# A change to a kernel

A Trainium2 kernel in raw Bass. Each change is traced through the code before it is run; then its result is given, and at the end why.

## The inputs

From the reference program:

~~~python
kernel_name = 'mk_decoder_postln_d1_seqx_r4_1db7b8'
~~~

The reference program's inputs, by name, type and shape:

~~~text
x: float32 [8, 512, 256]
ctx_1024: float32 [8, 512, 256]
L0_attn_Wq: float32 [256, 256]
L0_attn_Wkv: float32 [256, 512]
L0_attn_q_g: float32 [16]
L0_attn_q_b: float32 [16]
L0_attn_k_g: float32 [16]
L0_attn_k_b: float32 [16]
L0_attn_Wwin: float32 [256, 32]
L0_attn_bwin: float32 [32]
L0_attn_Wout: float32 [256, 256]
L0_ffn_router_w: float32 [8, 256]
L0_ffn_expert_w1: float32 [8, 1024, 256]
L0_ffn_expert_w2: float32 [8, 256, 1024]
~~~

## The kernel

This version passes the check below. Parts that the changes do not touch are left out, as marked.

~~~python
from contextlib import ExitStack
import concourse.bass as bass
from concourse import mybir
F32 = mybir.dt.float32
I32 = mybir.dt.int32
U32 = mybir.dt.uint32
BF16 = mybir.dt.bfloat16
F16 = mybir.dt.float16
ALU = mybir.AluOpType
ACT = mybir.ActivationFunctionType
AX = mybir.AxisListType
P = 128
B, L, E = 8, 512, 256
T = B * L
C = E // P
H, D = 16, 16
K = 17
R = K // 2
CHUNK = T // P
ROWS = CHUNK + 2 * R
GROUPS = 4
GROUP = CHUNK // GROUPS
# ... lines 23 to 28 stand in the diff
SCALE = D ** -0.5
PENALTY = 1e4
W0 = (K + 1) // 2
LANES = D + 1
QK = K * H * LANES
ORDER = tuple(range(CHUNK - GROUP, CHUNK)) + tuple(range(CHUNK - GROUP))
X_QUAD = 4
K_PIECE = 2
K_PIECES = GROUP // K_PIECE
QT = L // P
TILES = T // P
GROUPS3 = TILES // QT
MASKED = 1e10
LOW = 10824
N_EXP, TOP, F = 8, 2, 1024
FB = F // P
EW = C * F
HALF = EW // 2
# ... lines 47 to 97 left out
def decoder_layer(nc, x, x_steps, ctx, ctx_t, Wq, Wkv, q_g, q_b, k_g, k_b, Wwin, bwin, Wout,
                  router_t, w1_t, w2_t, shape_consts, out):
    stack = ExitStack()
    with stack:
        def sb(name, shape, dt=F32):
            return stack.enter_context(nc.sbuf_tensor(name, shape, dt))
        def sem(name):
            return stack.enter_context(nc.semaphore(name))
# ... lines 106 to 109 left out
        arena = sb("arena", [P, LOW + (CHUNK + 2 * ROWS) * E])
# ... lines 111 to 123 left out
        def next_low(phase, *shape):
            start = low_used.get(phase, 0)
            n = 1
            for m in shape:
                n *= m
            low_used[phase] = start + n
            assert start + n <= LOW, (phase, start + n)
            return carve(low, start, *shape)
# ... lines 132 to 134 left out
        ones_pp = ones_col[:, :].to_broadcast([P, P])
# ... lines 136 to 212 left out
        bias3 = next_low("end", GROUPS3, QT)
        q_all = carve(big, 0, CHUNK, E)
        k_all = carve(big, CHUNK * E, ROWS, E)
        v_all = carve(big, (CHUNK + ROWS) * E, ROWS, E)
        qk_prod = carve(mid, 0, K, H, LANES)
        av_prod = [carve(mid, QK, W0, E), carve(mid, QK + W0 * E, K - W0, E)]
        av_last = [carve(mid, 0, W0, E), carve(mid, W0 * E, K - W0, E)]
        x_step = carve(mid, 0, 2, X_QUAD, C, P)
        act_qk = carve(mid, QK, 2, 2 * E)
        cen_qk = carve(mid, QK + 4 * E, 2, 2 * E)
        sq_qk = carve(mid, QK + 8 * E, 2, 2 * E)
        head_r = carve(mid, QK + 12 * E, GROUP, 2 * H)
        gate = next_low("window", CHUNK, H, R + 1)
        gains = next_low("window", 2, D)
        win_bias = next_low("window", 2 * H)
# ... lines 228 to 234 stand in the diff
        mean1 = next_low("window", CHUNK)
        rstd1 = next_low("window", CHUNK)
        score = next_low("window", 2, K * H)
        prob = next_low("window", 2, K * H)
        peak = next_low("window", 2, H)
        total = next_low("window", 2, H)
        inv_total = next_low("window", 2, H)
        win = carve(low, low_used["window"], CHUNK, 2 * H)
        w_piece = next_low("window", 2, PIECE)
        w_squares = next_low("window", 2, PIECES)
        w_sum = next_low("window", 2)
        w_in = carve(low, low_used["window"], C, QKVW)
        mixed_t = next_low("window", 2, C, P)
        tanh_y = next_low("window", 2, E)
        x_res = next_low("window", 2, E)
        y_sb = next_low("window", 2, E)
        psum = stack.enter_context(nc.psum_tensor("psum", [P, 8, 512], F32))
        q_psum = psum[:, 2:4, 0:E]
        raw = psum[:, 6, 0:K * H]
        last_inv = psum[:, 6, K * H:K * H + H]
        squares_beside = psum[:, 7, 0:E]
# ... lines 256 to 262 stand in the diff
        win_sig = psum[:, 7, 0:CHUNK // 2 * 2 * H].rearrange("p (n x) -> p n x", x=2 * H)
        count_psum = psum[:, 4, 0:P]
        count_and_gap = sem("count_and_gap")
        weights_loaded = sem("weights_loaded")
        fills_made = sem("fills_made")
        halo_zeroed = sem("halo_zeroed")
        w_in_loaded = sem("w_in_loaded")
        gains_loaded = sem("gains_loaded")
        x_first_loaded = sem("x_first_loaded")
# ... lines 272 to 278 stand in the diff
        centred = sem("centred")
        squared = sem("squared")
        var_done = sem("var_done")
        halo_loaded = sem("halo_loaded")
        sig_done = sem("sig_done")
        gained = sem("gained")
        var_eps = sem("var_eps")
        root_done = sem("root_done")
        gate_done = sem("gate_done")
        rstd_heads = sem("rstd_heads")
        q_scaled = sem("q_scaled")
        newton_step = sem("newton_step")
        k_scaled = sem("k_scaled")
        k_ready = sem("k_ready")
        q_ready = sem("q_ready")
        width_done = sem("width_done")
        gate_arg = sem("gate_arg")
# ... lines 296 to 356 left out
        w_piece_loaded = sem("w_piece_loaded")
# ... lines 358 to 404 left out
        def _(sp):
# ... lines 406 to 428 left out
            sp.dma_start(router_w[:, :, :], router_t.rearrange("(c p) n -> p c n", p=P)).then_inc(weights_loaded, 16)
            for m in range(2, 6):
                load_x_steps(m)
            def load_halos(kv):
                for left in (True, False):
                    if kv is k_all:
                        sp.wait_ge(k_ready, K_PIECES * (1 if left else 2))
                    for b in range(B):
                        a, z = b * PER, (b + 1) * PER
                        if left:
                            sp.dma_start(kv[a + 1:z, 0:R, :], kv[a:z - 1, CHUNK:CHUNK + R, :]).then_inc(halo_loaded, 16)
                        else:
                            sp.dma_start(kv[a:z - 1, R + CHUNK:ROWS, :], kv[a + 1:z, R:2 * R, :]).then_inc(halo_loaded, 16)
            sp.wait_ge(halo_zeroed, 4)
            sp.wait_ge(silu_done, 2 * GROUP)
            load_halos(v_all)
            for m in range(6, CHUNK // X_QUAD):
                load_x_steps(m)
            load_halos(k_all)
            sp.wait_ge(sig_done, 2)
            def load_x_res(t, u, i):
                if past(t, 1):
                    sp.wait_ge(w_squared, 2 * t)
                for k, w in enumerate((w1_t, w2_t)):
                    parts = w.rearrange("e r c -> (e r c)").rearrange("(n p x) -> n p x", p=P, x=PIECE)
                    sp.dma_start(w_piece[:, k, :], parts[bass.ds(t, 1)].rearrange("a p x -> p (a x)")).then_inc(w_piece_loaded, 16)
                if past(t, 2):
                    sp.wait_ge(res_summed, t - 1)
                sp.dma_start(x_res[:, u, :], x_chunk[:, bass.ds(t, 1), :].rearrange("p a e -> p (a e)")).then_inc(x_res_loaded[u], 16)
            steps(sp, CHUNK, load_x_res)
            for a, z in PARTS:
                sp.wait_ge(x1_ready, min(z, CHUNK - LAG))
                if z > CHUNK - LAG:
                    sp.wait_ge(x1_last, z - (CHUNK - LAG))
                sp.dma_start(x1_chunk[:, a:z, :], q_all[:, a:z, :]).then_inc(x1_stored, 16)
            def load_sequence(b, u, i):
                if past(b, 2):
                    sp.wait_ge(sum2_done, QT * (b - 1))
# ... lines 467 to 506 left out
        def _(pe):
# ... lines 508 to 544 left out
            def turn_last_sum():
                pe.wait_ge(mixed_copied, CHUNK - 2)
                pe.wait_ge(last_av_ready, 2 + LAST_SUMS)
                for c in range(C):
                    last = nc.tensor.matmul(psum[:, 1, c * P:(c + 1) * P], av_last[0][:, 0, c * P:(c + 1) * P], ident,
                                            start=(c == 0), stop=(c == C - 1), skip_group_check=True)
                last.then_inc(av_used, 2)
            def project_out(t, u):
                pe.wait_ge(mixed_copied, t + 1)
                if past(t, 2):
                    pe.wait_ge(y_parts, t - 1)
                    pe.wait_ge(res_kept, t - 1)
                for c in range(C):
                    last = nc.tensor.matmul(psum[:, 4 + u, 0:E], mixed_t[:, u, c, :], w_out[:, c, :],
                                            start=(c == 0), stop=(c == C - 1))
                last.then_inc(y_done, 1)
# ... lines 561 to 569 stand in the diff
                nc.tensor.matmul(res_psum[:, u, :], ident, x_res[:, u, :], start=True, stop=False, skip_group_check=True)
                nc.tensor.matmul(res_psum[:, u, :], ident, tanh_y[:, u, :], start=False, stop=True,
                                 skip_group_check=True).then_inc(res_summed, 1)
            steps(pe, CHUNK - 2, mix, 4)
            sum_window(CHUNK - 2, 0, 0)
            add_x(CHUNK - 3, 1, CHUNK // 2 - 2)
            sum_window(CHUNK - 2, 0, 1)
            turn_last_sum()
            project_out(CHUNK - 2, 0)
            project_out(CHUNK - 1, 1)
            add_x(CHUNK - 2, 0, CHUNK // 2 - 1)
            add_x(CHUNK - 1, 1, CHUNK // 2 - 1)
            pe.wait_ge(y_parts, CHUNK)
            pe.wait_ge(w_summed, 1)
            nc.tensor.matmul(psum[:, 0, 0:2], ones_pp, w_sum[:, :], start=True, stop=True).then_inc(w_total, 1)
            def transpose_x1(u, c):
# ... lines 586 to 745 left out
        def _(act):
# ... lines 747 to 751 left out
            def silu(n, u):
                act.wait_ge(qkv_done, n + 1)
                if n >= 2:
                    act.wait_ge(centred, n - 1)
                nc.scalar.activation(act_qk[:, u, :], psum[:, u, :], ACT.Silu)
                nc.scalar.activation(v_all[:, ORDER[n] + R, :], psum[:, 2 + u, 0:E], ACT.Silu)
                nc.scalar.activation(win[:, n, :], psum[:, 2 + u, E:E + 2 * H], ACT.Copy).then_inc(silu_done, 1)
            def head_roots(j):
                act.wait_ge(var_eps, j + 1)
                nc.scalar.activation(head_root[j], head_var[j], ACT.Sqrt).then_inc(root_done, 1)
            def half_of(k):
                return slice(k * CHUNK // 2, (k + 1) * CHUNK // 2)
            def win_silus(k):
                act.wait_ge(win_biased, k + 1)
                nc.scalar.activation(win[:, half_of(k), :], win[:, half_of(k), :], ACT.Silu).then_inc(win_silu, 1)
# ... lines 767 to 774 stand in the diff
                if n:
                    square(n - 1, (n - 1) % 2)
                if n % GROUP == 1 and n > GROUP:
                    head_roots(n // GROUP - 1)
                if n == 2 * GROUP + 2:
# ... lines 780 to 785 stand in the diff
                    act.wait_ge(y_done, t - 1)
                nc.scalar.activation(mixed_t[:, u], psum[:, u:u + 1, 0:C * P].rearrange("p a (c n) -> p (a c) n", n=P),
                                     ACT.Copy).then_inc(mixed_copied, 1)
            def parts_of_y(t, u):
                act.wait_ge(y_done, t + 1)
                if past(t, 2):
                    act.wait_ge(res_summed, t - 1)
                nc.scalar.activation(tanh_y[:, u, :], psum[:, 4 + u, 0:E], ACT.Tanh, scale=0.5).then_inc(tanh_done, 1)
                nc.scalar.activation(y_sb[:, u, :], psum[:, 4 + u, 0:E], ACT.Copy)
                act.wait_ge(tanh_done, t + 1)
                nc.scalar.activation(tanh_y[:, u, :], tanh_y[:, u, :], ACT.Copy, scale=0.5, bias=0.5).then_inc(y_parts, 1)
            def mixed_out(t, u):
                copy_mixed(t, u)
                parts_of_y(t, u)
            def copy_queries(t, u):
                if past(t, 2):
# ... lines 802 to 804 left out
                nc.scalar.activation(q_psum[:, u:u + 1, :], row(q_all, t), ACT.Copy).then_inc(q_beside, 1)
            def lay_penalties(t, gate_at):
                if past(t, 1):
                    act.wait_ge(qk_summed, t)
                gates = row(gate, t + gate_at).rearrange("p a h r -> p r (a h)")
                lane = qk_prod[:, :, :, D]
                nc.scalar.activation(lane[:, R:, :], gates, ACT.Copy, scale=-PENALTY / SCALE).then_inc(penalties_laid, 1)
                nc.scalar.activation(lane[:, R - 1::-1, :], gates[:, 1:, :], ACT.Copy,
                                     scale=-PENALTY / SCALE).then_inc(penalties_laid, 1)
            def window(t, u, i, gate_at, more=True):
                act.wait_ge(score_ready, t + 1)
                nc.scalar.activation(score[:, u, :], score[:, u, :], ACT.Exp, scale=SCALE).then_inc(exp_done, 1)
# ... lines 817 to 836 left out
            def keep(t, u):
                act.wait_ge(res_summed, t + 1)
                nc.scalar.activation(row(q_all, t), res_psum[:, u:u + 1, :], ACT.Copy,
                                     accum_out=res_sum[:, bass.ds(t, 1)]).then_inc(res_kept, 1)
            def take_mean(t):
                act.wait_ge(res_kept, t + 1)
                nc.scalar.activation(neg_mean[:, bass.ds(t, 1)], res_sum[:, bass.ds(t, 1)], ACT.Copy,
                                     scale=-1.0 / E).then_inc(res_mean_made, 1)
            def take_spread(t):
                act.wait_ge(res_mean_made, t + 1)
                if past(t, 1):
                    act.wait_ge(res_squared, t)
                nc.scalar.activation(squares_beside, q_all[:, bass.ds(t, 1), :].rearrange("p a e -> p (a e)"), ACT.Square,
                                     bias=neg_mean[:, bass.ds(t, 1)],
                                     accum_out=res_spread[:, bass.ds(t, 1)]).then_inc(res_squared, 1)
            def norm1(t):
                if not isinstance(t, int) or t % GROUP == 0:
                    act.wait_ge(norm1_shift, t // GROUP + 1)
                nc.scalar.activation(row(q_all, t), row(q_all, t), ACT.Identity, bias=mean1[:, bass.ds(t, 1)],
                                     scale=rstd1[:, bass.ds(t, 1)]).then_inc(x1_ready, 1)
            act.wait_ge(silu_done, CHUNK)
            act.wait_ge(q_ready, 2 * order_of_group(0) + 2)
            for t in range(2):
                copy_queries(t, t)
            square(CHUNK - 1, 1)
            win_silus(1)
# ... lines 863 to 870 stand in the diff
            steps(act, LAG, lambda t, u, i: window(t, u, i, GROUP), LAG)
            steps(act, turn - 2, lambda t, u, i: window(t, u, i, GROUP), LAG, LAG)
            window(turn - 2, 0, turn // 2 - 1, GROUP)
            window(turn - 1, 1, turn // 2 - 1, GROUP - CHUNK)
            steps(act, CHUNK - 2, lambda t, u, i: window(t, u, i, GROUP - CHUNK), turn, turn)
            for t in range(CHUNK - 2, CHUNK):
                window(t, t % 2, t // 2, GROUP - CHUNK, more=False)
            take_mean(CHUNK - 4)
            take_spread(CHUNK - 4)
            keep(CHUNK - 3, 1)
            take_mean(CHUNK - 3)
            take_spread(CHUNK - 3)
            copy_mixed(CHUNK - 2, 0)
            copy_mixed(CHUNK - 1, 1)
            parts_of_y(CHUNK - 2, 0)
            parts_of_y(CHUNK - 1, 1)
# ... lines 887 to 890 left out
            def copy_x1t(b):
                for c in range(C):
# ... lines 893 to 895 left out
                    nc.scalar.activation(x1_t[:, c, :], psum[:, 4 + c, :], ACT.Copy).then_inc(tok_copied, 1)
            def attend(b, u, i, more=True):
                if past(b, 1):
                    high_parts(b - 1, 0)
                def exp(t):
# ... lines 901 to 905 left out
                    nc.scalar.activation(probs[:, t % 2, 0:(t + 1) * P], psum[:, t, 0:(t + 1) * P], ACT.Exp,
                                         bias=bias2[:, u, t:t + 1], scale=1.0 / E ** 0.5,
                                         accum_out=row_sum[:, u, t:t + 1]).then_inc(exp2_done, 1)
                def copy(t):
# ... lines 910 to 916 left out
                    nc.scalar.activation(probs_t[:, t % 2, 0:t + 1, :], psum[:, 4 + t % 2, 0:(t + 1) * P].rearrange(
                        "p (k n) -> p k n", n=P), ACT.Copy).then_inc(pt_copied, 1)
# ... lines 919 to 935 left out
            def high_part(e, k, half):
# ... lines 937 to 940 left out
                part = slice(half * HALF, (half + 1) * HALF)
                nc.scalar.activation(w_high[:, bass.ds(e, 1), k, part], w_f32[:, bass.ds(e, 1), k, part],
                                     ACT.Copy, scale=w_scale[:, k:k + 1]).then_inc(w_high_made, 1)
# ... lines 944 to 946 left out
            def keep_x2(b, u):
                act.wait_ge(normed2, QT * (b + 1))
                nc.scalar.activation(x2[:, bass.ds(QT * b, QT), :], x1_n[:, u], ACT.Copy).then_inc(x2_ready, QT)
            def x2_transposed(b):
                act.wait_ge(x2t_done, b + 1)
                nc.scalar.activation(x2_t[:, :, :], psum[:, 6:8, :], ACT.Copy).then_inc(x2t_copied, 1)
# ... lines 953 to 957 left out
            for t in range(QT):
                act.wait_ge(tile_turned, t + 1)
                nc.scalar.activation(x2_t[:, :, t * P:(t + 1) * P], psum[:, t, 0:C * P].rearrange("p (c n) -> p c n", n=P),
                                     ACT.Copy).then_inc(tile_copied, 1)
# ... lines 962 to 964 left out
            nc.scalar.activation(count_psum, consts[:, AT_COUNT:AT_COUNT + P], ACT.Copy).then_inc(count_and_gap, 1)
# ... lines 966 to 968 left out
            def lot(s, v, i):
                u = v % 2
                act.wait_ge(rows_t_done, s + 1)
                nc.scalar.activation(rows_hi[:, u, :], psum[:, u, 0:E], ACT.Copy, scale=2.0 ** X_BITS).then_inc(rows_high, 1)
# ... lines 973 to 976 left out
            def result_beside(s, v, i):
# ... lines 978 to 982 left out
                nc.scalar.activation(y_side[:, u, :], psum[:, 6 + u, E:2 * E], ACT.Identity,
                                     scale=gate_col[:, v, :]).then_inc(y_beside, 1)
            def gelu(s, u):
# ... lines 986 to 988 left out
                nc.scalar.activation(hid[:, u, :].rearrange("p (h f) -> p h f", h=2), psum[:, 2 + 2 * u:4 + 2 * u, :], ACT.Gelu,
                                     scale=up_scale).then_inc(gelu_done, 1)
            act.wait_ge(routing_products, 2)
            nc.scalar.activation(gates_t[0:TOP * TILES, :], psum[0:TOP * TILES, 3, 0:P], ACT.Copy).then_inc(gates_copied, 1)
            for i in range(TOP * TILES // PART):
                act.wait_ge(slot_tiles, i + 1)
                nc.scalar.activation(is_slot[:, i * PART:(i + 1) * PART, SLOTS:], is_slot[:, i * PART:(i + 1) * PART, SLOTS:],
                                     ACT.Copy, scale=consts[:, AT_ROW:AT_ROW + 1]).then_inc(slots_marked, 1)
# ... lines 997 to 1004 left out
            def norm3(g):
                act.wait_ge(shift3_made, g + 1)
                for t in range(QT if g < GROUPS3 - 1 else QT // 2):
                    nc.scalar.activation(sum3[:, g, t, :], sum3[:, g, t, :], ACT.Identity, bias=bias3[:, g, t:t + 1],
                                         scale=rstd3[:, g, t:t + 1]).then_inc(out_ready, 1)
# ... lines 1010 to 1012 left out
        def _(pool):
            def done(ins, signal, count):
                ins.then_inc(signal, 1)
                pool.wait_ge(signal, count)
            nc.gpsimd.memset(ones_col[:, :], 1.0).then_inc(fills_made, 1)
            nc.gpsimd.memset(v_all[:, 0:R, :], 0.0).then_inc(halo_zeroed, 1)
            nc.gpsimd.memset(v_all[:, R + CHUNK:ROWS, :], 0.0).then_inc(halo_zeroed, 1)
            nc.gpsimd.memset(minus_half[:, :], -0.5).then_inc(fills_made, 1)
            pool.wait_ge(fills_made, 2)
            def gain_qk(n, u):
                pool.wait_ge(centred, n + 1)
                at, apart = ORDER[n] * E, (CHUNK + R) * E
                both = big[:, at:at + 2 * apart].rearrange("p (m x) -> p m x", x=apart)[:, :, 0:E]
                nc.gpsimd.tensor_tensor(both.rearrange("p m (h d) -> p m h d", d=D),
                                        cen_qk[:, u, :].rearrange("p (m h d) -> p m h d", m=2, d=D),
                                        gains.unsqueeze(2).to_broadcast([P, 2, H, D]), ALU.mult).then_inc(gained, 1)
# ... lines 1029 to 1031 left out
            def scale_queries(j, half):
                pool.wait_ge(gained, GROUP * (j + 1))
                pool.wait_ge(rstd_heads, j + 1)
                part = queries_of(j, half).rearrange("p s (h d) -> p s h d", d=D)
                rstd = query_rstd[:, j % 2, half * GROUP // 2:(half + 1) * GROUP // 2, :]
                nc.gpsimd.tensor_tensor(part, part, rstd.unsqueeze(3).to_broadcast([P, GROUP // 2, H, D]),
                                        ALU.mult).then_inc(q_scaled, 1)
            def shift_queries(j, half):
                pool.wait_ge(q_scaled, 2 * j + half + 1)
                part = queries_of(j, half).rearrange("p s (h d) -> p (s h) d", d=D)
                nc.gpsimd.tensor_tensor(part, part, biases[:, 0:1, :].to_broadcast([P, GROUP // 2 * H, D]),
                                        ALU.add).then_inc(q_ready, 1)
            pool.wait_ge(gains_loaded, 16 * 5)
            def finish_queries(n):
                j, at = (n - 4) // GROUP - 1, (n - 4) % GROUP
                if j >= 0 and at % 4 == 0:
# ... lines 1048 to 1056 stand in the diff
                                             score[:, u, :].rearrange("p (h w) -> p h w", w=K),
                                             inv_total[:, u, :].unsqueeze(2).to_broadcast([P, H, K]), ALU.mult), prob_made, t + 1)
                for half, (a, n) in enumerate(((0, W0), (W0, K - W0))):
                    if past(t, 1):
                        pool.wait_ge(av_used, 2 * t + half - 1)
                    values = v_all[:, bass.ds(t + a, n), :].rearrange("p w (h d) -> p w h d", d=D)
                    weights = prob[:, u, :].rearrange("p (h w) -> p w h", w=K)[:, a:a + n, :].unsqueeze(3)
                    weights = weights.to_broadcast([P, n, H, D])
                    nc.gpsimd.tensor_tensor(av_prod[half][:, :, :].rearrange("p w (h d) -> p w h d", d=D),
                                            values, weights, ALU.mult).then_inc(av_ready, 1)
            def silu_y(t, u):
                pool.wait_ge(y_parts, t + 1)
                nc.gpsimd.tensor_tensor(tanh_y[:, u, :], tanh_y[:, u, :], y_sb[:, u, :], ALU.mult).then_inc(silu_y_made, 1)
            def window(t, u, i):
                pool.wait_ge(peak_found, t + 1)
                scores = score[:, u, :].rearrange("p (h w) -> p h w", w=K)
                nc.gpsimd.tensor_tensor(scores, scores, peak[:, u, :].unsqueeze(2).to_broadcast([P, H, K]),
                                        ALU.subtract).then_inc(score_ready, 1)
# ... lines 1075 to 1084 left out
            def norm_part(k):
# ... lines 1086 to 1088 left out
                nc.gpsimd.tensor_scalar(rstd, res_spread[:, a:z], 1.0 / E, EPS, ALU.mult, ALU.add).then_inc(norm1_step, 1)
# ... lines 1090 to 1093 left out
            for k in range(3):
                steps(pool, PARTS[k][1] + 4, window, 6, PARTS[k - 1][1] + 4 if k else 0)
                norm_part(k)
            steps(pool, CHUNK, window, 6, PARTS[2][1] + 4)
# ... lines 1098 to 1103 left out
            for i in range(TOP * TILES // PART):
                pool.wait_ge(slot_hits, i + 1)
                pairs = slice(i * PART, (i + 1) * PART)
                nc.gpsimd.tensor_tensor(is_slot[:, pairs, 0:SLOTS], is_slot[:, pairs, SLOTS:],
                                        consts[:, AT_TILE + i * PART:AT_TILE + (i + 1) * PART].unsqueeze(2)
                                        .to_broadcast([P, PART, SLOTS]), ALU.mult).then_inc(slot_tiles, 1)
# ... lines 1110 to 1125 left out
            def send(s, v):
# ... lines 1127 to 1129 left out
                nc.gpsimd.indirect_dma_start(sum_dram, bass.IndirectOffsetOnAxis(slot_dst[:, s:s + 1], 0), y_rows[:, v, :], None,
                                             compute_op=ALU.add).then_inc(y_added, 16)
# ... lines 1132 to 1141 left out
        def _(dve):
            def done(ins, signal, count):
                ins.then_inc(signal, 1)
                dve.wait_ge(signal, count)
            def variance(n, u):
                dve.wait_ge(squared, n + 1).then_inc(dve_waited, 1)
                nc.vector.tensor_reduce(head_var[n // GROUP][:, n % GROUP, :], sq_qk[:, u, :].rearrange("p (x d) -> p x d", d=D),
                                        op=ALU.add, axis=AX.X).then_inc(var_done, 1)
            def centre(n, u):
                dve.wait_ge(silu_done, n + 1)
                heads = act_qk[:, u, :].rearrange("p (x d) -> p x d", d=D)
                done(nc.vector.tensor_reduce(head_sum[:, u, :], heads, op=ALU.add, axis=AX.X), head_mean_summed, n + 1)
                if n >= 2:
                    dve.wait_ge(gained, n - 1)
                nc.vector.scalar_tensor_tensor(cen_qk[:, u, :].rearrange("p (x d) -> p x d", d=D),
                                               head_sum[:, u, :].unsqueeze(2).to_broadcast([P, 2 * H, D]), -1.0 / D, heads,
                                               ALU.mult, ALU.add).then_inc(centred, 1)
            def add_eps(j):
                dve.wait_ge(var_done, (j + 1) * GROUP)
                nc.vector.tensor_scalar(head_var[j], head_var[j], 1.0 / D, EPS, ALU.mult, ALU.add).then_inc(var_eps, 1)
# ... lines 1162 to 1167 left out
            def newton_end(j):
# ... lines 1169 to 1171 left out
                nc.vector.tensor_scalar(var, var, -0.5, 1.5, ALU.mult, ALU.add).then_inc(newton_step, 1)
            def rstd_of_heads(j):
                var = head_var[j]
                dve.wait_ge(newton_step, 4 * j + 4)
                if j >= 2:
                    dve.wait_ge(q_scaled, 2 * j - 2)
                nc.vector.tensor_tensor(query_rstd[:, j % 2], var[:, :, 0:H], head_r[:, :, 0:H], ALU.mult).then_inc(rstd_heads, 1)
                nc.vector.tensor_tensor(key_rstd, var[:, :, H:2 * H], head_r[:, :, H:2 * H], ALU.mult).then_inc(k_scaled, 1)
            def scale_keys(j, piece):
                if piece == 0:
                    dve.wait_ge(k_scaled, j + 1)
                    dve.wait_ge(gained, GROUP * (j + 1))
                n = K_PIECE * piece
                first = R + ORDER[GROUP * j + n]
                keys = k_all[:, first:first + K_PIECE, :].rearrange("p s (h d) -> p s h d", d=D)
                nc.vector.tensor_tensor(keys, keys, key_rstd[:, n:n + K_PIECE, :].unsqueeze(3).to_broadcast([P, K_PIECE, H, D]),
                                        ALU.mult).then_inc(k_ready, 1)
            def add_win_bias(k):
                half = slice(k * CHUNK // 2, (k + 1) * CHUNK // 2)
# ... lines 1191 to 1212 stand in the diff
                pads = k_all[:, rows_at:rows_at + R, :].rearrange("p r (h d) -> p (r h) d", d=D)
                nc.vector.tensor_scalar(pads, biases[:, 1:2, :].to_broadcast([P, R * H, D]), -1.0, None,
                                        ALU.mult).then_inc(halo_zeroed, 1)
            dve.wait_ge(win_bias_beside, 1)
            for n in range(CHUNK):
                centre(n, n % 2)
                if n:
                    variance(n - 1, (n - 1) % 2)
                j, at = n // GROUP - 1, n % GROUP
                if j >= 1 and at == 0:
                    scale_keys(j - 1, K_PIECES - 1)
                if j >= 0:
                    if at == 0:
                        add_eps(j)
                    if at == 2:
                        newton_begin(j)
                    if at == 3:
                        newton_end(j)
                    if at == 4:
                        rstd_of_heads(j)
                    if at >= 5:
# ... lines 1234 to 1244 stand in the diff
                variance(CHUNK - 1, 1)
                add_eps(GROUPS - 1)
            def last_gates():
# ... lines 1248 to 1256 stand in the diff
                if past(t, 2):
                    dve.wait_ge(prob_made, t - 1)
                nc.vector.tensor_reduce(score[:, u, :].rearrange("p (h w) -> p w h", w=K), qk_prod, op=ALU.add,
                                        axis=AX.X).then_inc(qk_summed, 1)
            def window(t, u, i):
                dve.wait_ge(q_beside, t + 1)
                queries = q_psum[:, u:u + 1, :].to_broadcast([P, K, E])
                nc.vector.tensor_tensor(qk_prod[:, :, :, 0:D], queries.rearrange("p w (h d) -> p w h d", d=D),
                                        k_all[:, bass.ds(t, K), :].rearrange("p w (h d) -> p w h d", d=D),
                                        ALU.mult).then_inc(qk_multiplied, 1)
                if isinstance(t, int) and t == 0:
                    last_heads()
                if past(t, 1):
                    sum_up(t - 1, 1 - u)
                if not (isinstance(t, int) and t == 0):
# ... lines 1272 to 1282 left out
            def sum_up(t, u):
                dve.wait_ge(exp_done, t + 1)
                nc.vector.tensor_reduce(total[:, u, :], score[:, u, :].rearrange("p (h w) -> p h w", w=K), op=ALU.add,
# ... lines 1286 to 1292 left out
            for g in range(GROUPS):
                if g == 1:
                    dve.wait_ge(k_ready, K_PIECES * GROUPS)
                steps(dve, (g + 1) * GROUP, window, 8, g * GROUP, 4)
# ... lines 1297 to 1299 left out
            done(nc.vector.tensor_tensor(raw.rearrange("p (h w) -> p h w", w=K), score[:, 1, :].rearrange("p (h w) -> p h w", w=K),
                                         last_inv.unsqueeze(2).to_broadcast([P, H, K]), ALU.mult), last_prob, 2)
            for half, (a, n) in enumerate(((0, W0), (W0, K - W0))):
                values = v_all[:, CHUNK - 1 + a:CHUNK - 1 + a + n, :].rearrange("p w (h d) -> p w h d", d=D)
                weights = raw.rearrange("p (h w) -> p w h", w=K)[:, a:a + n, :].unsqueeze(3).to_broadcast([P, n, H, D])
                nc.vector.tensor_tensor(av_last[half].rearrange("p w (h d) -> p w h d", d=D), values, weights,
                                        ALU.mult).then_inc(last_av_ready, 1)
            def add_rows(into, rows, signal, count):
                done(nc.vector.tensor_tensor(into, into, rows, ALU.add), signal, count)
# ... lines 1309 to 1315 left out
            def norm_rows(part):
                a, z = PARTS[part]
                dve.wait_ge(norm1_shift, part + 1)
                for t in range(max(a, CHUNK - LAG), z):
                    nc.vector.tensor_scalar(q_all[:, t, :], q_all[:, t, :], rstd1[:, t:t + 1], mean1[:, t:t + 1], ALU.mult,
                                            ALU.add).then_inc(x1_last, 1)
# ... lines 1322 to 1324 left out
            nc.vector.tensor_reduce(w_sum[:, :], w_squares[:, :, :], op=ALU.add, axis=AX.X).then_inc(w_summed, 1)
# ... lines 1326 to 1329 left out
            done(nc.vector.tensor_scalar(w_exp, w_exp, F32_BIAS + 2, None, ALU.add), w_exps, 3)
            done(nc.vector.tensor_scalar(w_exp, w_exp, 1, None, ALU.logical_shift_right), w_exps, 4)
            hid_bits = TOP_BITS - (E.bit_length() - 1) // 2
            for col, k, sign, add in ((0, 0, -1, 2 * F32_BIAS + TOP_BITS), (1, 1, -1, 2 * F32_BIAS + TOP_BITS),
                                      (2, 0, 1, -X_BITS - TOP_BITS), (3, 0, -1, 2 * F32_BIAS + hid_bits),
                                      (4, 0, 1, -hid_bits), (5, 1, 1, -TOP_BITS)):
                nc.vector.tensor_scalar(scale_bits[:, col:col + 1], w_exp[:, k:k + 1], sign, add, ALU.mult, ALU.add).then_inc(w_exps, 1)
            dve.wait_ge(w_exps, 10)
            nc.vector.tensor_scalar(scale_bits[:, 0:6], scale_bits[:, 0:6], F32_MANT, None, ALU.logical_shift_left).then_inc(w_scaled, 1)
            def attend(b, u, i, more=True):
                def mask(t):
                    dve.wait_ge(s_done, QT * b + t + 1)
                    diag = psum[:, t, t * P:(t + 1) * P]
                    nc.vector.tensor_tensor(diag, diag, consts[:, AT_MASK:AT_MASK + P], ALU.add).then_inc(masked, 1)
# ... lines 1344 to 1347 left out
                def scale_peaks(half):
                    part = slice(half * QT // 2, (half + 1) * QT // 2)
                    dve.wait_ge(peak_found2, QT * b + part.stop)
                    nc.vector.tensor_scalar(bias2[:, u, part], top_peak[:, u, part], -1.0 / E ** 0.5, None,
# ... lines 1352 to 1369 left out
                for t in range(QT):
                    dve.wait_ge(av_done, QT * b + t + 1)
                    done(nc.vector.reciprocal(inv_row[:, u, t:t + 1], row_sum[:, u, t:t + 1]), inv2_made, QT * b + t + 1)
                    nc.vector.scalar_tensor_tensor(x1_n[:, u, t, :], psum[:, 6 + t % 2, 0:E], inv_row[:, u, t:t + 1],
                                                   x1_n[:, u, t, :], ALU.mult, ALU.add).then_inc(sum2_done, 1)
# ... lines 1375 to 1383 left out
                nc.vector.tensor_scalar(rstd2[:, u, :], rstd2[:, u, :], EPS, None, ALU.add).then_inc(var_made, 1)
# ... lines 1385 to 1391 left out
            def low_part(e, k, half):
# ... lines 1393 to 1395 left out
                part = slice(half * HALF, (half + 1) * HALF)
                nc.vector.scalar_tensor_tensor(w_low[:, bass.ds(e, 1), k, part], w_f32[:, bass.ds(e, 1), k, part], w_scale[:, k:k + 1],
                                               w_high[:, bass.ds(e, 1), k, part], ALU.mult, ALU.subtract).then_inc(w_low_made, 1)
            def norm2(b, u):
                dve.wait_ge(rstd_ready, b + 1)
                for t in range(QT):
                    nc.vector.tensor_scalar(x1_n[:, u, t, :], x1_n[:, u, t, :], mean2[:, u, t:t + 1], rstd2[:, u, t:t + 1],
                                            ALU.subtract, ALU.mult).then_inc(normed2, 1)
# ... lines 1404 to 1427 left out
            nc.vector.tensor_tensor(top_v[:, 1, :], top_v[:, 1, :], top_v[:, 0, :], ALU.subtract).then_inc(gap_and_picks, 1)
            count = consts[:, AT_COUNT:AT_COUNT + P]
            done(nc.vector.tensor_tensor(chosen, top_i.unsqueeze(3).to_broadcast([P, TOP, TILES, N_EXP]),
                                         count[:, 0:N_EXP].unsqueeze(1).unsqueeze(1).to_broadcast([P, TOP, TILES, N_EXP]),
                                         ALU.is_equal), spot_step, 1)
            nc.vector.tensor_tensor(picked, chosen[:, 0].rearrange("p t n -> p n t"), chosen[:, 1].rearrange("p t n -> p n t"),
                                    ALU.add).then_inc(gap_and_picks, 1)
# ... lines 1435 to 1437 left out
            done(nc.vector.tensor_scalar(top_v[:, 0, :], top_v[:, 1, :], 1.0, None, ALU.add), gates_made, 1)
# ... lines 1439 to 1443 left out
            done(nc.vector.tensor_tensor_scan(upto.rearrange(flat), psum[:, 1, 0:TILES * N_EXP], picked.rearrange(flat), 0.0,
                                              ALU.add, ALU.max), scan_step, 2)
            nc.vector.tensor_copy(ends[:, 1:], upto[:, :, TILES - 1]).then_inc(scan_step, 1)
            nc.vector.tensor_tensor(place.rearrange(flat), upto.rearrange(flat), psum[:, 0, 0:TILES * N_EXP],
                                    ALU.add).then_inc(place_made, 1)
            dve.wait_ge(scan_step, 3)
            n_lots = 0
            def lots_done(ins):
                nonlocal n_lots
                n_lots += 1
                done(ins, lots_step, n_lots)
            lots_done(nc.vector.scalar_tensor_tensor(lots_i, ends[:, 1:], float(P - 1), ends[:, 0:N_EXP], ALU.add, ALU.subtract))
            lots_done(nc.vector.tensor_scalar(lots_i, lots_i, P.bit_length() - 1, None, ALU.logical_shift_right))
            lots_done(nc.vector.tensor_copy(lots_n, lots_i))
            lots_done(nc.vector.tensor_tensor_scan(lots_end, lots_n, lots_n, 0.0, ALU.add, ALU.max))
            lots_done(nc.vector.tensor_tensor(lots_n, lots_end, lots_n, ALU.subtract))
            lots_done(nc.vector.scalar_tensor_tensor(lots_n, lots_n, float(P), ends[:, 0:N_EXP], ALU.mult, ALU.subtract))
            dve.wait_ge(place_made, 1)
            done(nc.vector.tensor_tensor(place, place, lots_n.unsqueeze(2).to_broadcast([P, N_EXP, TILES]), ALU.add), place_made, 2)
            by_tile = place.rearrange("p n t -> p t n").unsqueeze(1).to_broadcast([P, TOP, TILES, N_EXP])
            done(nc.vector.tensor_tensor(placed, chosen, by_tile, ALU.mult), spot_step, 2)
            with nc.allow_low_precision(reason="one of the eight is a whole number, the others are zero"):
                found = nc.vector.tensor_reduce(spot_i[:, 0], placed, op=ALU.add, axis=AX.X)
# ... lines 1467 to 1472 left out
            for part in range(0, n_pairs, PART):
                nc.vector.tensor_tensor(is_slot[:, part:part + PART, SLOTS:],
                                        spot_slot[:, part:part + PART].unsqueeze(2).to_broadcast([P, PART, SLOTS]),
                                        count_psum[:, 0:SLOTS].unsqueeze(1).to_broadcast([P, PART, SLOTS]),
                                        ALU.is_equal).then_inc(slot_hits, 1)
            dve.wait_ge(spot_step, 5)
            for part in range(0, n_pairs, PART):
                nc.vector.tensor_tensor(is_row[:, part:part + PART, :],
                                        spot_row[:, part:part + PART].unsqueeze(2).to_broadcast([P, PART, P]),
                                        count_psum.unsqueeze(1).to_broadcast([P, PART, P]), ALU.is_equal).then_inc(rows_marked, 1)
            dve.wait_ge(routing_products, 3)
            n_slot = 0
            def slot_done(ins):
                nonlocal n_slot
                n_slot += 1
                done(ins, slot_step, n_slot)
            slot_done(nc.vector.tensor_copy(slot_f[:, 3, :], psum[:, 2, SLOTS:2 * SLOTS]))
            slot_done(nc.vector.scalar_tensor_tensor(slot_f[:, 1, :], psum[:, 2, 0:SLOTS], float(P), slot_f[:, 3, :],
                                                     ALU.mult, ALU.add))
            slot_done(nc.vector.tensor_scalar(slot_pair, slot_f[:, 1, :], -1.0, None, ALU.add))
            nc.vector.tensor_scalar(slot_src, slot_pair, T - 1, None, ALU.bitwise_and).then_inc(sources_made, 1)
            slot_done(nc.vector.tensor_scalar(slot_f[:, 2, :], slot_f[:, 1, :], 0.0, None, ALU.is_equal))
            nc.vector.tensor_tensor(slot_pair, slot_pair, slot_f[:, 2, :], ALU.add).then_inc(routed, 1)
            dve.wait_ge(sources_made, 1)
            nc.vector.scalar_tensor_tensor(slot_dst, slot_f[:, 2, :], consts[:, AT_ROW:AT_ROW + 1], slot_src, ALU.mult,
                                           ALU.add).then_inc(routed, 1)
            done(nc.vector.tensor_tensor(slot_past, count[:, 0:SLOTS].unsqueeze(2).to_broadcast([P, SLOTS, N_EXP]),
                                         lots_end.unsqueeze(1).to_broadcast([P, SLOTS, N_EXP]), ALU.is_ge), past_made, 1)
            done(nc.vector.tensor_reduce(slot_f[:, 0, :], slot_past, op=ALU.add, axis=AX.X), past_made, 2)
            done(nc.vector.tensor_scalar(slot_f[:, 0, :], slot_f[:, 0, :], float(N_EXP - 1), None, ALU.min), past_made, 3)
            half = SLOTS // 2
            words, word_sum = slot_f[:, 1, 0:half], slot_f[:, 1, half:]
            done(nc.vector.scalar_tensor_tensor(words, slot_f[:, 0, 1::2], float(N_EXP), slot_f[:, 0, 0::2], ALU.mult, ALU.add),
                 past_made, 4)
            done(nc.vector.tensor_copy(word_sum, words), past_made, 5)
            for back in (1, 2, 3):
                done(nc.vector.scalar_tensor_tensor(word_sum[:, back:], words[:, 0:half - back], float(N_EXP ** (2 * back)),
                                                    word_sum[:, back:], ALU.mult, ALU.add), past_made, 5 + back)
# ... lines 1511 to 1513 left out
            def lot(s, v, i):
                u = v % 2
                dve.wait_ge(rows_high, s + 1)
                nc.vector.scalar_tensor_tensor(rows_lo[:, u, :], psum[:, u, 0:E], 2.0 ** X_BITS, rows_hi[:, u, :], ALU.mult,
                                               ALU.subtract).then_inc(rows_low, 1)
# ... lines 1519 to 1522 left out
            def split_hidden(s, u):
# ... lines 1524 to 1527 left out
                nc.vector.scalar_tensor_tensor(hid_lo[:, u, :], hid[:, u, :], hid_scale, hid_hi[:, u, :], ALU.mult,
                                               ALU.subtract).then_inc(hid_low, 1)
            def result_out(s, v, i):
# ... lines 1531 to 1535 left out
                nc.vector.scalar_tensor_tensor(y_rows[:, v, :], psum[:, 6 + v % 2, 0:E], gate_col[:, v, :], y_side[:, v % 2, :],
                                               ALU.mult, ALU.add).then_inc(y_copied, 1)
# ... lines 1538 to 1545 left out
            def finish(g):
# ... lines 1547 to 1555 left out
                nc.vector.tensor_scalar(rstd3[:, g, :], rstd3[:, g, :], EPS, None, ALU.add).then_inc(var_made, 1)
# ... lines 1557 to 1564 left out
            for t in range(QT // 2, QT):
                nc.vector.tensor_scalar(sum3[:, g, t, :], sum3[:, g, t, :], mean3[:, g, t:t + 1], rstd3[:, g, t:t + 1],
                                        ALU.subtract, ALU.mult).then_inc(last_ready, 1)
# ... lines 1568 to 1594 left out
~~~

## The check

Each version is built for the chip and then run in the instruction-level simulator with its race detector on. The run must end, and the outputs must be finite and agree with the reference within bounds. A version can fail by a data race, a semaphore race, a deadlock, NaN or inf, wrong values, a read of memory that it has not written, or a refusal by the build. The simulator fills memory that was never written with NaN and refuses most reads of bytes that still belong to an earlier tile.

## Change 1, to the kernel above

~~~diff
--- before.py
+++ after.py
@@ -23,6 +23,7 @@
 PER = L // CHUNK
 PARTS = ((0, 8), (8, 16), (16, 24), (24, 30), (30, 32))
 LAG = 14
+GATE_PARTS = 3
 LAST_SUMS = 5
 QKVW = 3 * E + 2 * H
 EPS = 1e-5
@@ -228,7 +229,6 @@
         query_rstd = next_low("window", 2, GROUP, H)
         w_out = next_low("window", C, E)
         biases = next_low("window", 2, D)
-        sharp = next_low("window", CHUNK // 2, H)
         res_sum = next_low("window", CHUNK)
         neg_mean = next_low("window", CHUNK)
         res_spread = next_low("window", CHUNK)
@@ -256,7 +256,6 @@
         res_psum = psum[:, 4:6, E:2 * E]
         head_sum = psum[:, 4, 0:4 * H].rearrange("p (u x) -> p u x", u=2)
         bias_beside = psum[:, 4, 4 * H:6 * H]
-        edge = psum[:, 4, 256:256 + CHUNK // 2 * H].rearrange("p (n h) -> p n h", h=H)
         head_var = [psum[:, 6 - j % 2, 0:GROUP * 2 * H].rearrange("p (n x) -> p n x", x=2 * H) for j in range(GROUPS)]
         head_root = [psum[:, 6 - j % 2, 256:256 + GROUP * 2 * H].rearrange("p (n x) -> p n x", x=2 * H) for j in range(GROUPS)]
         key_rstd = psum[:, 6, K * H + H:K * H + H + GROUP * H].rearrange("p (n h) -> p n h", h=H)
@@ -272,7 +271,7 @@
         win_biased = sem("win_biased")
         win_silu = sem("win_silu")
         win_bias_beside = sem("win_bias_beside")
-        gate_arg_made = sem("gate_arg_made")
+        sharp_laid = sem("sharp_laid")
         x_step_loaded = [sem("x_step_loaded0"), sem("x_step_loaded1")]
         qkv_done = sem("qkv_done")
         silu_done = sem("silu_done")
@@ -561,9 +560,9 @@
             def mix(t, u, i):
                 for half in range(2):
                     sum_window(t, u, half)
+                project_out(t, u)
                 if past(t, 1):
                     add_x(t - 1, 1 - u, i if u else i - 1)
-                project_out(t, u)
             def add_x(t, u, i):
                 pe.wait_ge(x_res_loaded[u], 16 * i + 16)
                 pe.wait_ge(silu_y_made, t + 1)
@@ -767,8 +766,17 @@
             def win_sigmoids(k):
                 act.wait_ge(win_silu, k + 1)
                 nc.scalar.activation(win_sig, win[:, half_of(k), :], ACT.Sigmoid).then_inc(sig_done, 1)
+            def widths(k):
+                act.wait_ge(sig_done, k + 1)
+                nc.scalar.activation(win[:, half_of(k), H:2 * H], win_sig[:, :, H:2 * H], ACT.Copy, scale=9.5, bias=0.5).then_inc(width_done, 1)
+                nc.scalar.activation(win[:, half_of(k), 0:H], win_sig[:, :, 0:H], ACT.Copy, scale=float(R), bias=0.5).then_inc(width_done, 1)
+            def lay_sharp(k, part):
+                if part == 0:
+                    act.wait_ge(width_done, 3 * k + 2)
+                for r in range(3 * part, 3 * part + 3):
+                    nc.scalar.activation(gate[:, half_of(k), :, r], win[:, half_of(k), H:2 * H], ACT.Copy, scale=float(r)).then_inc(sharp_laid, 1)
             def gates(k):
-                act.wait_ge(gate_arg, k + 1)
+                act.wait_ge(gate_arg, GATE_PARTS * (k + 1))
                 nc.scalar.activation(gate[:, half_of(k)], gate[:, half_of(k)], ACT.Sigmoid).then_inc(gate_done, 1)
             for n in range(CHUNK):
                 silu(n, n % 2)
@@ -780,6 +788,10 @@
                     win_silus(0)
                 if n == 2 * GROUP + 4:
                     win_sigmoids(0)
+                if n == 2 * GROUP + 5:
+                    widths(0)
+                if 2 * GROUP + 6 <= n < 2 * GROUP + 6 + GATE_PARTS:
+                    lay_sharp(0, n - 2 * GROUP - 6)
             def copy_mixed(t, u):
                 act.wait_ge(av_used, 2 * t + 2)
                 if past(t, 2):
@@ -863,8 +875,11 @@
             gates(0)
             win_sigmoids(1)
             head_roots(GROUPS - 1)
+            widths(1)
             act.wait_ge(gate_done, 1)
             lay_penalties(0, GROUP)
+            for part in range(GATE_PARTS):
+                lay_sharp(1, part)
             gates(1)
             act.wait_ge(gate_done, 2)
             turn = CHUNK - GROUP
@@ -1048,9 +1063,27 @@
                     scale_queries(j, at // 4)
                 if j >= 0 and at % 4 == 2:
                     shift_queries(j, at // 4)
+            def widen_edge(k):
+                pool.wait_ge(width_done, 3 * k + 2)
+                edge, sharp = (win[:, k * CHUNK // 2:(k + 1) * CHUNK // 2, a:a + H] for a in (0, H))
+                nc.gpsimd.tensor_tensor(edge, edge, sharp, ALU.mult).then_inc(width_done, 1)
+            def gate_args(k, part):
+                pool.wait_ge(width_done, 3 * k + 3)
+                pool.wait_ge(sharp_laid, (R + 1) * k + 3 * part + 3)
+                edge = win[:, k * CHUNK // 2:(k + 1) * CHUNK // 2, 0:H]
+                args = gate[:, k * CHUNK // 2:(k + 1) * CHUNK // 2, :, 3 * part:3 * part + 3]
+                nc.gpsimd.tensor_tensor(args, args, edge.unsqueeze(3).to_broadcast([P, CHUNK // 2, H, 3]),
+                                        ALU.subtract).then_inc(gate_arg, 1)
             for n in range(CHUNK):
                 gain_qk(n, n % 2)
                 finish_queries(n)
+                if n == 2 * GROUP + 7:
+                    widen_edge(0)
+                if 2 * GROUP + 8 <= n < 2 * GROUP + 8 + GATE_PARTS:
+                    gate_args(0, n - 2 * GROUP - 8)
+            widen_edge(1)
+            for part in range(GATE_PARTS):
+                gate_args(1, part)
             def weigh_values(t, u):
                 pool.wait_ge(inv_ready, t + 1)
                 done(nc.gpsimd.tensor_tensor(prob[:, u, :].rearrange("p (h w) -> p h w", w=K),
@@ -1191,22 +1224,6 @@
                 dve.wait_ge(silu_done, half.stop)
                 nc.vector.tensor_tensor(win[:, half, :], win[:, half, :], bias_beside.unsqueeze(1).to_broadcast(
                     [P, CHUNK // 2, 2 * H]), ALU.add).then_inc(win_biased, 1)
-            def widths(k):
-                dve.wait_ge(sig_done, k + 1)
-                if k:
-                    dve.wait_ge(gate_arg, k)
-                nc.vector.tensor_scalar(sharp, win_sig[:, :, H:2 * H], 9.5, 0.5, ALU.mult, ALU.add).then_inc(width_done, 1)
-                nc.vector.tensor_scalar(edge, win_sig[:, :, 0:H], float(R), 0.5, ALU.mult, ALU.add).then_inc(width_done, 1)
-                dve.wait_ge(width_done, 3 * k + 2)
-                nc.vector.tensor_tensor(edge, edge, sharp, ALU.mult).then_inc(width_done, 1)
-            def gate_args(k, r):
-                if r == 0:
-                    dve.wait_ge(width_done, 3 * k + 3)
-                ins = nc.vector.scalar_tensor_tensor(gate[:, k * CHUNK // 2:(k + 1) * CHUNK // 2, :, r], sharp, float(r), edge,
-                                                     ALU.mult, ALU.subtract)
-                ins.then_inc(gate_arg_made, 1)
-                if r == R:
-                    dve.wait_ge(gate_arg_made, (k + 1) * (R + 1)).then_inc(gate_arg, 1)
             dve.wait_ge(gains_loaded, 16 * 5)
             nc.vector.tensor_copy(bias_beside, win_bias).then_inc(win_bias_beside, 1)
             for rows_at in (0, R + CHUNK):
@@ -1234,11 +1251,6 @@
                         scale_keys(j, at - 5)
                 if n == 2 * GROUP + 1:
                     add_win_bias(0)
-                if n == 2 * GROUP + 6:
-                    widths(0)
-                if 2 * GROUP + 7 <= n <= 2 * GROUP + 9:
-                    for r in range(3):
-                        gate_args(0, 3 * (n - 2 * GROUP - 7) + r)
             scale_keys(GROUPS - 2, K_PIECES - 1)
             add_win_bias(1)
             def last_heads():
@@ -1248,9 +1260,6 @@
                 newton_begin(GROUPS - 1)
                 newton_end(GROUPS - 1)
                 rstd_of_heads(GROUPS - 1)
-                widths(1)
-                for r in range(R + 1):
-                    gate_args(1, r)
             def sum_products(t, u):
                 dve.wait_ge(qk_multiplied, t + 1)
                 dve.wait_ge(penalties_laid, 2 * t + 2)
~~~

### Trace

1. Hunks in order:
   - `GATE_PARTS = 3` is added.
   - `sharp` (16×16 words of `low`) goes, and later "window" carves move down by 256 words.
   - `edge` (PSUM bank 4) goes.
   - Semaphore `gate_arg_made` becomes `sharp_laid`.
   - PE `mix`: `project_out(t)` now precedes `add_x(t-1)`.
   - ACT gains `widths` (bank 7 `win_sig` to SBUF `win`) and `lay_sharp` (`win` to `gate`); `gates` waits on `GATE_PARTS*(k+1)`.
   - ACT loop calls: `widths(0)` at n=21, `lay_sharp(0,·)` at n=22 to 24. In the tail, `widths(1)` follows `win_sigmoids(1)` and `head_roots`, and three `lay_sharp(1,·)` come before `gates(1)`.
   - Pool gains `widen_edge` and `gate_args`, on `win` and `gate`.
   - DVE loses `widths`, `gate_args` and their calls.

2. Names and legality. R = 8, so `gate` has 9 lanes and three parts of r = 0..2, 3..5, 6..8 cover them. `half_of(k)` has 16 rows, and `win_sig` has 16×32 words, so the shapes agree. Pool operands are `win` and `gate`, both carved from the SBUF arena. The Trainium skill says GpSimd cannot access PSUM, and none of these is PSUM. Dropping `sharp` frees space. Legal.

3. Semaphore counts. `width_done` for k=0: `widths(0)` gives 2, `widen_edge(0)` waits for 2 and gives 3, `gate_args(0)` waits for 3. For k=1: `widths(1)` gives 5, `widen_edge(1)` waits for 5 and gives 6. Could the increments of k=1 mix with the third of k=0? ACT reaches `widths(1)` after `gates(0)`, which waits `gate_arg` 3, itself behind `width_done` 3. Ordered. `sharp_laid`: part 0 of k=0 reaches 3, part 2 reaches 9; k=1 waits 12, 15, 18, against `(R+1)*1 + 3*part + 3`. `gate_arg` is 3, then 6. The counts meet.

4. Can the main loop hang? Pool at n=23 waits for `widths(0)`, issued by ACT at n=21. ACT's `silu(21)` needs `centred` 20, and DVE's `centre(19)` needs `gained` 18, which Pool gave earlier. Pool at n=26 waits `sharp_laid` 9, issued at ACT n=24, whose `silu` needs `centred` 23; `centre(22)` needs `gained` 21, supplied. No cycle in these lines.

5. Same-memory order for k=0. `lay_sharp(0,0)` waits `width_done` 2 before reading ACT's own write of sharp. `gate_args` waits on `sharp_laid` before rewriting those lanes, and `gates(0)` waits for all three parts. `win_sigmoids(1)` overwrites `win_sig` after `gates(0)`, hence after `widths(0)` has completed. `lay_penalties(0, GROUP)` reads gate row 8, half 0, after `gate_done` 1, while `lay_sharp(1,·)` writes rows 16 to 31. Closed.

6. `win` used to have its last access in `win_sigmoids(1)`; the DVE code afterwards worked on `sharp` and `edge`. Now `win` lives on. Who else holds those bytes? The lines are `win = carve(low, low_used["window"], CHUNK, 2 * H)` and then `w_piece = next_low("window", 2, PIECE)`. The plain `carve` does not advance `low_used`, so both start at the same word. `win` is 32×32 = 1024 words. The definition of `PIECE` is left out, but SP takes `parts[bass.ds(t, 1)]` for 32 trips of [128, PIECE] from w1 with 8×256×1024 = 2,097,152 elements. If these trips cover it, PIECE = 2,097,152/(32·128) = 512. So `w_piece[:, 0, :]` is words 0–511, `win` half 0, and `w_piece[:, 1, :]` is words 512–1023, half 1.

7. What holds SP back from filling `w_piece`? SP runs `load_halos(k_all)` with waits `k_ready` 4 and 8, then `sp.wait_ge(sig_done, 2)`, then `steps(sp, CHUNK, load_x_res)`. At t=0 `past(t, 1)` does not apply, so the first action is the two DMAs into `w_piece`. `sig_done` reaches 2 on completion of `win_sigmoids(1)`. Before the change this covered the last read of `win`.

8. Run the order after that increment. ACT: `win_sigmoids(1)` (`sig_done` = 2), `head_roots(3)`, then `widths(1)`, which writes win words 512–1023: sharp in columns H:2H, edge in 0:H of rows 16 to 31. Then `lay_sharp(1,·)` reads the sharp columns. Pool: `widen_edge(1)` rewrites the edge columns and `gate_args(1, 0..2)` reads them. SP, with `sig_done` = 2, starts the t=0 load of `w_piece[:, 1, :]` into the same words. Could any SP wait name a later event? `k_ready` 8 covers only two groups of keys and comes from DVE. `width_done`, `sharp_laid`, `gate_arg` and `gate_done` are absent from the printed SP lines between there and the DMA. Nothing orders the DMA write against `widths(1)`, nor against Pool's accesses.

9. Could completion time hide it? ACT's `head_roots(3)` must itself wait for `var_eps` 4 before `widths(1)`, so the DMA may land first or in the middle. Both sides are writes to one set of bytes with no edge, on every schedule, so a race detector sees the pair whatever the timing. Half 0 is safe: its `gate_args(0)` finished before `gates(0)`, which precedes `win_sigmoids(1)`.

10. PE reorder. `project_out(t)` waits `mixed_copied` t+1, `y_parts` t-1 and `res_kept` t-1; `res_kept` t-1 needs `add_x(t-2)`, issued in the preceding trip. That is consistent on PE alone. Whether ACT's `window` puts `keep(t-3)` ahead of `mixed_out(t-2)` stands in left-out lines 817 to 836, which decide whether a cycle exists; this stays open. `add_x` writes columns E:2E and `project_out` columns 0:E of banks 4 and 5, each group starting and stopping whole, so on one engine their order harms no partial sum.

11. Weighing. The semaphore arithmetic and the k=0 path hold. The unordered overlap of `w_piece[:, 1, :]` at t=0 with `win` rows 16 to 31 is certain from the printed lines and is met before the window loop gets far, so it ranks above the open question of step 10. Corrupted gates would also follow, but a data race between the SP load and the new ACT and Pool accesses is the forecast first failure.

Verdict before the run: it fails with a data race (chance of passing: 5 in 100).

### Result

The version failed with a data race.

~~~text
RaceCondition: Single-core race (core 0)
WRITE(arena) without proper synchronization with prior op WRITE(arena) that updates w_piece_loaded to 32, but this WRITE only waited on w_piece_loaded >= 0. The prior op is SDMA packets on HWDGE queue of SP (qSPDynamicHW) engines 0,1,2,3,4,5,6,7,8,9,10,11,12,13,14,15 (#57 on engine 0).
Prior Instruction I-120 :  SP DMACopy out=[dt.float32@arena_set+7328:[[43592, 128], [1, 512]]] in=[dt.float32@w2_t_set:[[512, 128], [1, 512]]] queue=qSPDynamicHW mode=Copy oob_is_err=True cce_op=AluOpType.bypass single_packet=False ant_dge_precooked=True  update:S[w_piece_loaded]+=16
Current Instruction I-6666 : ACT Activation wait:S[sig_done]>=2 out=[dt.float32@arena_set+7344:[[43592, 128], [32, 16], [1, 16]]] in=[dt.float32@psum_set+3600:[[4096, 128], [32, 16], [1, 16]], 0.5, 9.5, 0] func=ActivationFunctionType.Copy  update:S[width_done]++1
~~~

## Trying a fix

Step 8 found this fault. The message's prior write is the `w2_t` load into `w_piece[:, 1, :]` at arena word 7328; the current write is `widths(1)` at 7344. SP's `sig_done` wait must instead outlast Pool's last read of `win`, the sixth `gate_arg`.

~~~diff
--- before.py
+++ after.py
@@ -445,5 +445,5 @@
                 load_x_steps(m)
             load_halos(k_all)
-            sp.wait_ge(sig_done, 2)
+            sp.wait_ge(gate_arg, 2 * GATE_PARTS)
             def load_x_res(t, u, i):
                 if past(t, 1):
~~~

The sixth `gate_arg` completes after `widths(1)`, every `lay_sharp(1, part)`, `widen_edge(1)` and all `gate_args`, so no access to `win` remains when SP loads. It also follows `win_sigmoids(1)`, so the old ordering is kept. The printed producers of that count need none of the held loads, so no new cycle shows. The remaining risk is PE's reordered `mix` against the left-out part of ACT's `window`, which the first race may have hidden; that risk seems modest. Chance of passing: 85 in 100.

The patched version passed the check.

The run confirms that the sixth `gate_arg` is late enough, and that no fault hidden by the first stops the simulated run, `mix` order included; the patched version was not run on a chip. The patch cures the fault. It gives up the overlap of the `t=0` loads with the second half's gate work, also for the `w1_t` piece and `x_res`, which did not need it. No other printed place needs mending.

## Why change 1 failed

The rule, from the Trainium skill's architecture page, is that unordered concurrent accesses to the same memory are a real hazard. Before the change the last access to `win` was the read in `win_sigmoids(1)`, whose completion gave the second `sig_done`, so SP's wait protected these bytes. On a chip gate arguments or weight pieces could be corrupted too (not run).

The trace in hindsight. Steps 6 to 8 decided it. Step 6 computed `PIECE` as 512 without seeing its definition; the 512-word DMA in the message confirms it.

Step 10 left open a possible cycle in the reordered `mix`, resting on left-out lines 817 to 836. The patched version keeps that order and ran to the end in the simulator, so no deadlock arises there. Step 11 is too firm that corrupted gates would follow: where the load lands before `widths(1)` writes, the weight piece is what is overwritten.

To carry over. When a change gives a buffer later uses, find every buffer carved over the same words and check that the wait guarding the next owner's first write covers the new last access, not the old one.
